# A change to a kernel

A Trainium2 kernel in raw Bass. Each change is traced through the code before it is run; then its result is given, and at the end why.

## The inputs

From the reference program:

~~~python
kernel_name = 'mk_seq_preln_d2_jaxref_r8_5db1d4'
~~~

The reference program's inputs, by name, type and shape:

~~~text
L0_attn_x: float32 [4, 512, 256]
L0_attn_Wq: float32 [256, 256]
L0_attn_bq: float32 [256]
L0_attn_Wkv: float32 [32, 256]
L0_attn_bkv: float32 [32]
L0_ffn_gate_w: float32 [2, 256]
L0_ffn_w_gate: float32 [2, 1024, 256]
L0_ffn_w_up: float32 [2, 1024, 256]
L0_ffn_w_down: float32 [2, 256, 1024]
L1_attn_W_xproj: float32 [48, 256]
L1_attn_W_dt: float32 [256, 32]
L1_attn_b_dt: float32 [256]
L1_attn_A_log: float32 [256, 8]
L1_attn_D_param: float32 [256]
L1_ffn_gate_w: float32 [64, 256]
L1_ffn_w_gate: float32 [64, 256, 176]
L1_ffn_w_up: float32 [64, 256, 176]
L1_ffn_w_down: float32 [64, 176, 256]
L1_ffn_sh_gate: float32 [352, 256]
L1_ffn_sh_up: float32 [352, 256]
L1_ffn_sh_down: float32 [256, 352]
~~~

## The kernel

This version passes the check below. Parts that the changes do not touch are left out, as marked.

~~~python
from contextlib import ExitStack
import concourse.bass as bass
from concourse import mybir
F32 = mybir.dt.float32
U32 = mybir.dt.uint32
I32 = mybir.dt.int32
ALU = mybir.AluOpType
ACT = mybir.ActivationFunctionType
AX = mybir.AxisListType.X
P = 128
B, L, D = 4, 512, 256
N = B * L
# ... lines 13 to 16 left out
FF = 1024
HALF = FF // 512
# ... lines 19 to 22 left out
CHAIN_AT = [0] + [TILE_AT[b] - S0 for b in range(1, B + 1)]
# ... lines 24 to 27 left out
GROUPS = K * NS // GROUP
PER_CHUNK = GROUPS // K
HS_RING = 3
E, CAP, TOPK, F1 = 64, 64, 6, 176
REST = F1 - P
PAIRS = E // 2
# ... lines 34 to 38 left out
FSH = 2 * F1
SH_ROWS = [128, 128, FSH - 256]
XW = D + E
PER_TOKEN = 4
SETS = PER_TOKEN // 2
EMPTY_STEP = CAP + PER_TOKEN
# ... lines 45 to 51 stand in the diff
ROOT = 9
LN = 3 * J + ROOT
AT_DIFF, AT = 5, 10
RT_SEL, RT_DIFF = J + 1, J + 2
RT_OPS = [J + 11, J + 17, J + 23, J + 27]
RT_AT = [sum(RT_OPS[0:b]) for b in range(B + 1)]
# ... lines 58 to 76 left out
def wait_from_one(eng, sem, count):
    if not isinstance(count, int) or count > 0:
        eng.wait_ge(sem, count)
def wait_apart(eng, passed, *waits):
    for sem, value in waits:
        wait_from_one(eng, sem, value)
    if any(not isinstance(v, int) for _, v in waits):
        eng.sem_inc(passed, 1)
def build(nc, x, wq_t, bq, wkv_t, bkv, gate0, wg0_t, wu0_t, wd0_t, wx_t, wdt_t, b_dt, a_log, d_par,
          gate1_t, wgu1, wd1, shg_t, shu_t, shd_t, out):
    with ExitStack() as ctx:
# ... lines 88 to 91 left out
        def sem(name):
            return ctx.enter_context(nc.semaphore(name))
        x_res = sb("x_res", [P, B * J, D])
        ident = sb("ident", [P, P])
        before_me = sb("before_me", [P, P])
        ones = sb("ones", [P, P])
        tok_local = sb("tok_local", [P, J])
        last_slot = sb("last_slot", [P, J])
        tok_value = sb("tok_value", [P, B * J])
# ... lines 101 to 103 left out
        slot_no = sb("slot_no", [E, CAP])
        sum_no = sb("sum_no", [P, PAIRS])
        zeros = sb("zeros", [P, XW])
# ... lines 107 to 111 left out
        big = sb("big", [P, 2 * K * 2 * FF + 2 * 8 * D])
        gu0 = big[:, 0:2 * K * 2 * FF].rearrange("p (e k g f) -> p e k g f", e=2, k=K, g=2)
        dn0 = big[:, 2 * K * 2 * FF:].rearrange("p (e c d) -> p e c d", e=2, c=8)
        front_sizes = dict(front_t=K * S0 * P, xn_f=J * D, xn_t=K * J * P, act_buf=4 * 512, mix=J * D, xs=S0 * D)
        front_area = sb("front_area", [P, sum(front_sizes.values())])
        in_front, start = {}, 0
        for name, size in front_sizes.items():
            in_front[name] = front_area[:, start:start + size]
            start += size
        pair_size = 4 * FSH + 3 * D
# ... lines 122 to 131 left out
        def pair_in(mem, at_gu, at_dn, mem_dn):
            gu1.append(mem[:, at_gu:at_gu + 4 * FSH].rearrange("p (a f) -> p a f", a=4))
            dn1.append((mem_dn[:, at_dn:at_dn + 2 * D], mem_dn[0:2 * REST, at_dn + 2 * D:at_dn + 3 * D]))
        def pairs_in(mem, count):
            for n in range(count):
                pair_in(mem, n * pair_size, n * pair_size + 4 * FSH, mem)
        pairs_in(big, AHEAD_IN_BIG)
        pairs_in(front_area, AHEAD_IN_FRONT)
        pair_in(big, AHEAD_IN_BIG * pair_size, AHEAD_IN_FRONT * pair_size, front_area)
        pairs_in(scan_area, AHEAD_IN_SCAN)
        pair_in(front_weights, 0, AHEAD_IN_SCAN * pair_size, scan_area)
# ... lines 143 to 148 left out
        w_g1 = sb("w_g1", [P, K, E])
        column_sums = sb("column_sums", [P, E])
# ... lines 151 to 169 left out
        slot_idx = sb("slot_idx", [P, B, J], U32)
        slot_w = sb("slot_w", [P, B, J])
        xs_end = front_sizes["front_t"] + 2 * J * D
        xs = [mem.rearrange("p (s d) -> p s d", s=S0) for mem in (in_front["xs"], front_area[:, xs_end - S0 * D:xs_end])]
# ... lines 174 to 191 left out
        sc = sb("sc", [P, J, E])
        sc66 = sb("sc66", [P, J, E + 2])
        sc_s = sb("sc_s", [P, 3, J])
        top = sb("top", [P, J, 8])
        marked = sb("marked", [P, J, E + 2])
        placed = att_s[:].rearrange("p r n -> p (r n)")[:, 0:J * E]
# ... lines 198 to 203 left out
        idx_get, idx_put = (att_s[:].rearrange("p r n -> p (r n)")[:, n:n + PAIRS].bitcast(U32)
                            for n in (J * E, J * E + PAIRS))
        area = bc[:].rearrange("p n l -> p (n l)")
        at = [0]
        def carve(n):
            at[0] += n
            return area[:, at[0] - n:at[0]]
        ids_t = carve(E)
        xg = [carve(XW) for _ in range(ROW_RING)]
        xg_t = carve(2 * K * P).rearrange("p (s k t) -> p s k t", s=2, k=K)
        sig1 = carve(2 * F1).rearrange("p (s f) -> p s f", s=2)
        h1 = carve(2 * (F1 + REST)).rearrange("p (s f) -> p s f", s=2)
        h1_t = carve(4 * P).rearrange("p (s c t) -> p s c t", s=2, c=2)
        pairs_in(carve(pair_size), 1)
# ... lines 218 to 225 stand in the diff
        ssm_ps = ps("ssm_ps")
# ... lines 227 to 238 stand in the diff
        w_attn_loaded = sem("w_attn_loaded")
        w_ffn_loaded = sem("w_ffn_loaded")
        w_ssm_loaded = sem("w_ssm_loaded")
        w_tail_loaded = sem("w_tail_loaded")
        pool_consts = sem("pool_consts")
# ... lines 244 to 298 left out
        gu1_filled = sem("gu1_filled")
        tanh1_ready = sem("tanh1_ready")
        silu1_steps = sem("silu1_steps")
        h1_ready = sem("h1_ready")
        gaps_clear = sem("gaps_clear")
        h1_turned = sem("h1_turned")
# ... lines 305 to 310 stand in the diff
        part_steps = sem("part_steps")
        out_ready = sem("out_ready")
        passed = {e: sem(f"passed_{e}") for e in ("sp", "pool", "pe", "dve")}
        plan = """
            ffn_load.0.0 attn_in.0.0 awake.0.0 attn_turn.0.0 awake.0.1 attn_in.1.0 attn_qkv.0.0 attn_qkv.0.1 attn_in.2.0
            attn_qkv.0.2 awake.0.2 awake.0.3 awake.0.4 attn_qkv.0.3 attn_score.0.0 attn_turn.1.0 awake.0.5 attn_qkv.1.0
# ... lines 317 to 351 left out
        def stage_of(name, batch, part="0"):
            return name, int(batch), int(part)
# ... lines 354 to 374 left out
        def run_pairs(part):
            for p in range(PAIRS):
                part(p)
        block = ctx.enter_context(nc.Block())
        @block.sync
        def _(sp):
# ... lines 381 to 384 left out
            sp.dma_start(x_res[:, 0:J, :], xv[:, 0:J, :]).then_inc(x_loaded[0], 16)
# ... lines 386 to 391 left out
            for b in range(1, B):
                sp.dma_start(x_res[:, b * J:(b + 1) * J, :], xv[:, b * J:(b + 1) * J, :]).then_inc(x_loaded[b], 16)
# ... lines 394 to 415 left out
            def ffn_out(b, _):
                wait_from_one(sp, yt_loaded, b * 16 * J)
                rows = ysorted_dram[b > 0].rearrange("(s p) d -> p s d", p=P)
                at = CHAIN_AT[b]
                if b:
                    sp.wait_ge(ysorted_clear, 16)
                for first, last in ((0, TILES_OF[b] - 1), (TILES_OF[b] - 1, TILES_OF[b])):
                    sp.wait_ge(y_copied, TILE_AT[b] + last)
                    sp.dma_start(rows[:, at + first:at + last, :], xs[b % 2][:, first:last, :]).then_inc(ys_stored, 16)
# ... lines 425 to 433 left out
            def places(b, _):
                wait_apart(sp, passed["sp"], (scores_copied, b + 1))
                sp.dma_start(table[0:N, :].rearrange("(b j p) d -> p b j d", b=B, p=P)[:, b, :, :],
                             xf[:]).then_inc(table_stored, 16)
            def ssm_exp(b, _):
                for j in range(J):
                    sp.dma_start(part_of[b * J + j].rearrange("p (r d) -> p r d", r=PER_TOKEN),
                                 zeros[:, 0:D].unsqueeze(1).broadcast_to([P, PER_TOKEN, D])).then_inc(parts_clear, 16)
            def weights(p):
# ... lines 443 to 456 left out
                else:
                    sp.wait_ge(down1_filled, p - RING + 1)
# ... lines 459 to 469 left out
            sp.wait_ge(pool_consts, 13)
            run(sp, dict(ffn_load=ffn_load, ffn_out=ffn_out, ssm_proj=ssm_proj, ssm_exp=ssm_exp, places=places,
                         weights_ahead=weights_ahead, weights_more=weights_more),
                [(misc, MISCS, ("ssm_proj",))])
            for p in range(RING - 1, PAIRS):
# ... lines 475 to 481 stand in the diff
        def _(pool):
            nc.gpsimd.memset(zeros[:], 0.0).then_inc(pool_consts, 1)
            nc.gpsimd.memset(ones[:], 1.0).then_inc(pool_consts, 1)
            nc.gpsimd.memset(ident[:], 0.0).then_inc(pool_consts, 1)
            pool.wait_ge(pool_consts, 3)
            nc.gpsimd.affine_select(out=ident[:], in_=ident[:], compare_op=ALU.not_equal, fill=1.0, base=0,
                                    pattern=[[-1, P]], channel_multiplier=1).then_inc(pool_consts, 1)
            nc.gpsimd.affine_select(out=before_me[:], in_=ones[:], compare_op=ALU.is_gt, fill=0.0, base=0,
                                    pattern=[[1, P]], channel_multiplier=-1).then_inc(pool_consts, 1)
            for dst, pattern, base, mult in ((tok_local[:], [[P, J]], 0, 1),
                                             (last_slot[:], [[-P, J]], SLOTS - 1, -1),
                                             (tok_value[:], [[-PER_TOKEN * L, B], [-PER_TOKEN * P, J]],
                                              PER_TOKEN * N, -PER_TOKEN),
# ... lines 495 to 498 left out
                                             (sum_no[:], [[0, PAIRS // SETS], [2, SETS]], 0, 0)):
                nc.gpsimd.iota(dst, pattern, base=base, channel_multiplier=mult,
# ... lines 501 to 503 left out
            for i, rows in enumerate(sorted_dram):
                into = rows.rearrange("(s p) d -> p s d", p=P)
                pool.dma_start(into, zeros[:, 0:D].unsqueeze(1).broadcast_to(into.shape)).then_inc(sorted_clear[i], 16)
            into = ysorted_dram[1].rearrange("(s p) d -> p s d", p=P)[:, S0:, :]
            pool.dma_start(into, zeros[:, 0:D].unsqueeze(1).broadcast_to(into.shape)).then_inc(ysorted_clear, 16)
            empty_rows = table[N:TABLE_ROWS, :].rearrange("(a p) d -> p a d", p=P)
            pool.dma_start(empty_rows, zeros[:].unsqueeze(1).broadcast_to(empty_rows.shape)
                           ).then_inc(scratch_clear, 16)
            def route_slots(b, _):
                wait_apart(pool, passed["pool"], (ln_steps[1], (b + 1) * LN), (route_steps, RT_AT[b + 1]))
                pool.wait_ge(sorted_clear[b > 0], 16)
                for j in range(J):
                    pool.indirect_dma_start(sorted_dram[b > 0], bass.IndirectOffsetOnAxis(slot_idx[:, b, j:j + 1], 0),
                                            xn_f[:, j, :], None).then_inc(rows_sorted, 16)
            def ffn_out(b, _):
                wait_apart(pool, passed["pool"], (ys_stored, (b + 1) * 32))
                for j in range(J):
                    pool.indirect_dma_start(xs[b % 2][:, j, :], None, ysorted_dram[b > 0],
                                            bass.IndirectOffsetOnAxis(slot_idx[:, b, j:j + 1], 0)).then_inc(yt_loaded, 16)
            def gates(b, _):
                wait_apart(pool, passed["pool"], (gate_steps, (b + 1) * GT), (ln_steps[3], (b + 1) * LN))
                nc.gpsimd.tensor_copy(xf[:, :, D:XW], sc66[:, :, 0:E]).then_inc(scores_copied, 1)
            def fetch(p):
                pool.indirect_dma_start(xg[p % ROW_RING], None, table,
                                        bass.IndirectOffsetOnAxis(idx_get[:, p:p + 1], 0)
                                        ).then_inc(xg_loaded[p % ROW_RING], 16)
            def tables(b, _):
# ... lines 531 to 533 left out
                pool.wait_ge(parts_clear, 16 * TILES)
                for p in range(ROW_RING):
                    fetch(p)
            run(pool, dict(route_slots=route_slots, ffn_out=ffn_out, gates=gates, tables=tables))
            for p in range(PAIRS):
                pool.wait_ge(yo_halves, 2 * (p + 1))
                if p + ROW_RING < PAIRS:
                    fetch(p + ROW_RING)
                if p >= SETS:
# ... lines 543 to 548 stand in the diff
            expert_of, gu_use, h_use = {}, {}, {}
            def transposes(blocks, *ready):
                slot, use = turn.next()
                wait_apart(pe, passed["pe"], (turn_moved, use - 1), *ready)
                for col, rows, width, src in blocks:
                    mm = pe.transpose(turn_ps[slot][0:width, col:col + rows], src, ident[0:rows, 0:rows])
# ... lines 555 to 565 left out
            def awake(b, _):
# ... lines 567 to 570 left out
                for _ in range(2):
                    pe.matmul(ssm_ps[:, 0:D], ident[:], zeros[:, 0:D], start=True, stop=True)
# ... lines 573 to 576 left out
            def attn_qkv(b, j):
# ... lines 578 to 581 left out
                for k in range(K):
                    mm = pe.matmul(turn_ps[slot][:, 0:QKV], xn_attn_t[:, k, j, :], w_qkv[:, k, :],
                                   start=(k == 0), stop=(k == K - 1))
                mm.then_inc(turn_filled, 1)
            def route_slots(b, _):
# ... lines 587 to 589 left out
                pe.matmul(misc_ps[:, 0:J], before_me[:], rt[:, 6, 0:J], start=True, stop=True)
                pe.matmul(misc_ps[:, J:2 * J], ones[:], rt[:, 6, 0:J], start=True, stop=True).then_inc(misc_filled, 1)
# ... lines 592 to 599 left out
            def ffn(b, s):
                j, half = s // HALF, s % HALF
# ... lines 602 to 604 left out
                for g, bank in ((0, gate_ps[slot]), (1, up_ps[slot])):
                    for k in range(K):
                        mm = pe.matmul(bank[:], xs_t[:, k, j, :],
                                       gu0[:, expert_of[b, j], k, g, half * 512:(half + 1) * 512],
# ... lines 609 to 614 left out
            def ffn_down(b, j):
# ... lines 616 to 618 left out
                for half in range(HALF):
                    for c in range(4):
                        mm = pe.matmul(misc_ps[:, 0:D], h0_t[:, half, c * P:(c + 1) * P],
                                       dn0[:, expert_of[b, j], half * 4 + c, :],
                                       start=(half == 0 and c == 0), stop=(half == HALF - 1 and c == 3))
# ... lines 624 to 627 left out
            def ssm_proj(b, _):
                _, use = misc.next()
                pe.wait_ge(misc_moved, use)
                for k in range(K):
                    mm = pe.matmul(misc_ps[0:R + 2 * NS, :], w_x[:, k, :], y_fm[:, k, :],
                                   start=(k == 0), stop=(k == K - 1))
                mm.then_inc(misc_filled, 1)
                for c in range(K):
                    _, use = misc.next()
                    pe.wait_ge(misc_moved, use)
                    pe.matmul(misc_ps[:], w_dt[:, c * P:(c + 1) * P], x_dbl[0:R, :], start=True, stop=True
                              ).then_inc(misc_filled, 1)
            def ssm_sum(b, g):
# ... lines 641 to 650 left out
                for n in range(GROUP):
                    last = g % PER_CHUNK == PER_CHUNK - 1 and n == GROUP - 1
                    for j in range(J):
                        mm = pe.matmul(ssm_ps[:, tokens[j]], hs[:, g % HS_RING, n, tokens[j]], ident[:],
                                       is_transpose=True, start=False, stop=last, skip_group_check=True)
                mm.then_inc(group_summed, 1)
            def gates_in(b, _):
                pe.wait_ge(w_tail_loaded, 16 * 5)
                if b == B - 1:
                    turn_tiles(x_res[:, b * J:(b + 1) * J, :], J, after_ssm=b)
# ... lines 661 to 664 left out
            def gates(b, _):
                _, use = misc.next()
                pe.wait_ge(misc_moved, use)
                for j in range(J):
                    for k in range(K):
                        turned = back_t if b == B - 1 else gate_t[b]
                        mm = pe.matmul(misc_ps[:, j * E:(j + 1) * E], turned[:, k, j, :], w_g1[:, k, :],
                                       start=(k == 0), stop=(k == K - 1))
                if b == 0:
                    for k in range(K):
                        mm = pe.matmul(misc_ps[:, J * E:(J + 1) * E], ones[:], w_g1[:, k, :],
                                       start=(k == 0), stop=(k == K - 1))
                mm.then_inc(misc_filled, 1)
            def places(b, _):
                transposes([(q * P, P, P, placed[:, q * P:(q + 1) * P]) for q in range(2)], (top_steps, (b + 1) * TOP))
            def shared_mm(b, m):
# ... lines 681 to 683 left out
                for g, bank in ((0, gate_ps[slot]), (1, up_ps[slot])):
# ... lines 685 to 692 left out
            def shared_out(b, h):
# ... lines 694 to 696 left out
                shared_down(misc_ps, h).then_inc(misc_filled, 1)
            def shared_down(bank, h):
                for jj in range(2):
                    for m, rows in enumerate(SH_ROWS):
# ... lines 701 to 711 left out
            def turn_rows(p):
# ... lines 713 to 715 left out
                for k in range(K):
                    mm = pe.transpose(turn_ps[0][:, k * P:(k + 1) * P], xg[slot][:, k * P:(k + 1) * P], ident[:])
# ... lines 718 to 728 left out
            def turn_h1(p):
# ... lines 730 to 734 left out
                pe.transpose(turn_ps[1][:, 0:P], mine[:, 2 * REST:], ident[:])
                pe.transpose(turn_ps[1][0:2 * REST, P:2 * P], mine[:, 0:2 * REST], ident[:]).then_inc(h1_turned, 1)
            def down1(p):
# ... lines 738 to 745 left out
                mm.then_inc(down1_filled, 1)
            def pair(p):
                gate_up1(p)
                if p + 1 < PAIRS:
                    turn_rows(p + 1)
                if p >= 1:
# ... lines 752 to 757 stand in the diff
            turn_h1(PAIRS - 1)
            down1(PAIRS - 2)
# ... lines 760 to 769 stand in the diff
                mm.then_inc(parts_summed, 1)
        @block.scalar
        def _(act):
            act.preload_act_table_set("exp_and_others")
            turn, misc, gu, _ = rings()
            def move_turned(out_ap, of_bank):
                slot, use = turn.next()
                act.wait_ge(turn_filled, use + 1)
                nc.scalar.copy(out_ap, of_bank(turn_ps[slot])).then_inc(turn_moved, 1)
# ... lines 779 to 785 left out
            def attn_qkv(b, j):
# ... lines 787 to 789 left out
                nc.scalar.copy(qkv[:, j, :], turn_ps[slot][:, 0:QKV]).then_inc(turn_moved, 1)
# ... lines 791 to 809 left out
            def ffn_down(b, j):
                _, use = misc.next()
                act.wait_ge(misc_filled, use + 1)
                nc.scalar.copy(xs[b % 2][:, j, :], misc_ps[:, 0:D]).then_inc(misc_moved, 1)
# ... lines 814 to 822 left out
            def ssm_proj(b, _):
# ... lines 824 to 826 left out
                nc.scalar.copy(x_dbl[:], misc_ps[0:R + 2 * NS, :]).then_inc(misc_moved, 1)
                wait_from_one(act, dbu_ready, b * GROUPS)
                for c in range(K):
                    _, use = misc.next()
                    act.wait_ge(misc_filled, use + 1)
                    nc.scalar.activation(sp_z[:, c, :], misc_ps[:], ACT.Identity, bias=bdt_col[:, c:c + 1]
# ... lines 833 to 844 left out
            def ssm_delta(b, _):
                act.wait_ge(dve_consts, 6)
                for i, square in enumerate((soft_s0, soft_s1)):
# ... lines 848 to 880 left out
            def tables(b, _):
                move_turned(ids_t, lambda bank: bank[:, 0:E])
# ... lines 883 to 887 left out
            def move_rows(p):
                act.wait_ge(xg_turned, p + 1)
                nc.scalar.copy(xg_t[:, p % 2, :, :], turn_ps[0][:, 0:K * P].rearrange("p (k t) -> p k t", k=K)
                               ).then_inc(xgt_ready, 1)
            def move_h1(p):
                act.wait_ge(h1_turned, p + 1)
                nc.scalar.copy(h1_t[:, p % 2, :, :], turn_ps[1][:, 0:2 * P].rearrange("p (c t) -> p c t", c=2)
                               ).then_inc(h1t_ready, 1)
            def pair(p):
                act.wait_ge(gu1_filled, p + 1)
                wait_from_one(act, h1_ready, 3 * (p - 1))
                nc.scalar.activation(sig1[:, p % 2, :], gate_ps[p % 2][:, 0:F1], ACT.Tanh, scale=0.5
                                     ).then_inc(tanh1_ready, 1)
                if p + 1 < PAIRS:
                    move_rows(p + 1)
                if p >= 1:
                    move_h1(p - 1)
# ... lines 905 to 911 stand in the diff
        def _(dve):
            turn, misc, gu, silu_ring = rings()
            tt, ts, stt = nc.vector.tensor_tensor, nc.vector.tensor_scalar, nc.vector.scalar_tensor_tensor
            reduce, recip = nc.vector.tensor_reduce, nc.vector.reciprocal
            def wide(ap, n):
                return ap.unsqueeze(2).broadcast_to([P, ap.shape[1], n])
            def norm(n, b, dst):
                s, w, mv = ln_steps[n], ln_w[n], ln_mv[n]
                for j in range(J):
                    nc.vector.bn_stats(ln_st[n][:, j, :], x_res[:, b * J + j, :]).then_inc(s, 1)
# ... lines 922 to 925 left out
                ts(w[:, 0, :], mv[:, :, 1], EPS, None, ALU.add).then_inc(s, 1)
# ... lines 927 to 929 left out
                ts(r.bitcast(I32), v.bitcast(I32), -0.5, float(HALF_EXPONENT), ALU.mult, ALU.add).then_inc(s, 1)
                dve.wait_ge(s, root + 2)
                tt(t, r, r, ALU.mult).then_inc(s, 1)
                dve.wait_ge(s, root + 3)
                tt(t, t, v, ALU.mult).then_inc(s, 1)
                dve.wait_ge(s, root + 4)
                stt(out=t, in0=t, scalar=-10.0 / 3.0, in1=t, op0=ALU.add, op1=ALU.mult).then_inc(s, 1)
                dve.wait_ge(s, root + 5)
                stt(out=r, in0=t, scalar=5.0, in1=r, op0=ALU.add, op1=ALU.mult).then_inc(s, 1)
                dve.wait_ge(s, root + 6)
                tt(t, r, r, ALU.mult).then_inc(s, 1)
                dve.wait_ge(s, root + 7)
                stt(out=t, in0=t, scalar=-0.5 / CUBE ** 3, in1=v, op0=ALU.mult, op1=ALU.mult).then_inc(s, 1)
                dve.wait_ge(s, root + 8)
                stt(out=r, in0=t, scalar=1.5 / CUBE, in1=r, op0=ALU.add, op1=ALU.mult).then_inc(s, 1)
# ... lines 945 to 948 left out
            def apply_norm(n, b, dst, j):
                ts(dst[:, j, 0:D], x_res[:, b * J + j, :], ln_mv[n][:, j, 0:1], ln_w[n][:, 2, j:j + 1],
# ... lines 951 to 958 left out
            def attn_score(b, _):
# ... lines 960 to 964 left out
                tt(qkv, qkv, b_qkv[:].unsqueeze(1).broadcast_to([P, J, QKV]), ALU.add).then_inc(attn_steps, 1)
                dve.wait_ge(attn_steps, b * AT + 1)
                tt(w4, q4, k4, ALU.mult).then_inc(attn_steps, 1)
                dve.wait_ge(attn_steps, b * AT + 2)
                reduce(score, mix.rearrange("p j (h d) -> p (j h) d", h=H), AX, ALU.add).then_inc(attn_steps, 1)
                dve.wait_ge(attn_steps, b * AT + 3)
                reduce(best, score.unsqueeze(2), AX, ALU.max).then_inc(attn_steps, 1)
                dve.wait_ge(attn_steps, b * AT + 4)
                tt(diff, score, best, ALU.subtract).then_inc(attn_steps, 1)
            def attn_add(b, _):
                v4 = qkv[:, :, D + HD:QKV].unsqueeze(2).broadcast_to([P, J, H, HD])
                dve.wait_ge(attn_exp, b + 1)
                reduce(den, ex.unsqueeze(2), AX, ALU.add).then_inc(attn_steps, 1)
# ... lines 978 to 980 left out
                tt(prob, ex, rec, ALU.mult).then_inc(attn_steps, 1)
                dve.wait_ge(attn_steps, b * AT + 8)
                tt(w4, v4, prob.rearrange("p (j h) -> p j h", j=J).unsqueeze(3).broadcast_to([P, J, H, HD]),
                   ALU.mult).then_inc(attn_steps, 1)
                dve.wait_ge(attn_steps, b * AT + 9)
                xb = x_res[:, bass.ds(b * J, J), :]
                tt(xb, xb, mix, ALU.add).then_inc(attn_steps, 1)
                wait_apart(dve, passed["dve"], (attn_steps, (b + 1) * AT))
            def route_gate(b, _):
# ... lines 990 to 993 left out
                if b == 0:
                    dve.wait_ge(w_attn_loaded, 16 * 3)
                    tt(g0_row[:, 1, :], g0_row[:, 1, :], g0_row[:, 0, :], ALU.subtract).then_inc(gap_ready, 1)
# ... lines 997 to 1003 left out
                ts(rt[:, 6, 0:J], gap, 0.0, None, ALU.is_gt).then_inc(s, 1)
                stt(out=rt[:, 2, 0:J], in0=gap, scalar=-1.0, in1=gap, op0=ALU.mult, op1=ALU.min).then_inc(s, 1)
            def route_slots(b, _):
                s = route_steps
                dve.wait_ge(route_exp, b + 1)
                ts(rt[:, 4, 0:J], rt[:, 3, 0:J], 1.0, None, ALU.add).then_inc(s, 1)
# ... lines 1010 to 1013 left out
                nc.vector.tensor_copy(rt[:, 7, :], misc_ps[:, 0:2 * J]).then_inc(misc_moved, 1)
                dve.wait_ge(misc_moved, use + 1)
                nc.vector.tensor_tensor_scan(rt[:, 8, 0:J], ones[:, 0:J], rt[:, 7, J:2 * J], 0.0,
                                             ALU.mult, ALU.add).then_inc(s, 1)
                tt(rt[:, 9, 0:J], rt[:, 7, 0:J], rt[:, 7, J:2 * J], ALU.subtract).then_inc(s, 1)
# ... lines 1019 to 1021 left out
                tt(rt[:, 10, 0:J], rt[:, 6, 0:J], last_slot[:], ALU.mult).then_inc(s, 1)
                dve.wait_ge(s, RT_AT[b] + J + 7)
                tt(rt[:, 11, 0:J], rt[:, 9, 0:J], rt[:, 8, 0:J], ALU.add).then_inc(s, 1)
                dve.wait_ge(s, RT_AT[b] + J + 8)
                tt(rt[:, 12, 0:J], tok_local[:], rt[:, 11, 0:J], ALU.subtract).then_inc(s, 1)
                dve.wait_ge(s, RT_AT[b] + J + 9)
                tt(slot_idx[:, b, :], rt[:, 12, 0:J], rt[:, 10, 0:J], ALU.add).then_inc(s, 1)
                ts(rt_ex[:, b, :], tile_thr[:], rt[0:1, 8, J - 1:J], None, ALU.is_le).then_inc(s, 1)
            def chain_rows(b):
                s, n = route_steps, RT_AT[b] + J + 6
                count, edge0, edge1, tiles0, tiles1 = (rt_sums[:, row, :] for row in range(5))
                def col(of, g):
                    return of[:, g:g + 1]
                rank0, rank1, part = rt[:, 12, 0:J], rt[:, 11, 0:J], rt[:, 5, 0:J]
                before = col(count, b - 1) if b > 1 else 0.0
                dve.wait_ge(s, n)
                stt(out=rank1, in0=rt[:, 9, 0:J], scalar=before, in1=rt[:, 8, 0:J], op0=ALU.add, op1=ALU.add).then_inc(s, 1)
                ts(col(count, b), rt[:, 8, J - 1:J], before, None, ALU.add).then_inc(s, 1)
                dve.wait_ge(s, n + 2)
                below = rt_tiles[:, 0:J * b]
                ts(below, counts_down[:, J * (B - 1 - b):J * (B - 1)], col(count, b), float(P), ALU.is_gt, ALU.mult
                   ).then_inc(s, 1)
                stt(out=rank0, in0=tok_local[:], scalar=float(L * (b - 1)), in1=rank1, op0=ALU.add, op1=ALU.subtract
                    ).then_inc(s, 1)
                dve.wait_ge(s, n + 3)
                reduce(col(edge0, b), below, AX, ALU.add).then_inc(s, 1)
                dve.wait_ge(s, n + 5)
                ts(col(edge1, b), col(edge0, b), -1.0, float(CHAIN_AT[b + 1] * P), ALU.mult, ALU.add).then_inc(s, 1)
                n += 6
                dve.wait_ge(s, n)
                if b > 1:
                    for row in (0, 1):
                        tt(col((tiles0, tiles1)[row], b), col((edge0, edge1)[row], b), col((edge0, edge1)[row], b - 1),
# ... lines 1055 to 1058 left out
                ts(rt_ex[:, b, :], tile_at[:], first0[0:1, b:b + 1], None, ALU.is_ge).then_inc(s, 1)
                row1 = rt[:, 1, 0:J]
                ts(row1, rank1, col(edge0, 1), None, ALU.add).then_inc(s, 1)
                n += 2
                row0 = rank0
                for g in range(1, b):
                    dve.wait_ge(s, n)
                    ts(part, rank1, col(edge1, g), col(tiles0, g + 1), ALU.is_ge, ALU.mult).then_inc(s, 1)
                    dve.wait_ge(s, n + 1)
                    tt(row1, row1, part, ALU.add).then_inc(s, 1)
                    n += 2
                for g in range(1, b):
                    added = rt[:, 5, J:2 * J] if g == 1 else rt[:, 1, J:2 * J]
                    ts(added, rank0, col(edge0, g), col(edge1 if g == 1 else tiles1, g), ALU.is_ge, ALU.mult).then_inc(s, 1)
                n += b - 1
                for g in range(1, b):
                    added = rt[:, 5, J:2 * J] if g == 1 else rt[:, 1, J:2 * J]
                    dve.wait_ge(s, n)
                    tt(row0, row0, added, ALU.add).then_inc(s, 1)
                    n += 1
                dve.wait_ge(s, n)
                tt(row1, row1, row0, ALU.subtract).then_inc(s, 1)
                dve.wait_ge(s, n + 1)
                tt(row1, row1, rt[:, 6, 0:J], ALU.mult).then_inc(s, 1)
                dve.wait_ge(s, n + 2)
                tt(slot_idx[:, b, :], row0, row1, ALU.add).then_inc(s, 1)
# ... lines 1085 to 1098 left out
            def ffn_out(b, _):
                dve.wait_ge(yt_loaded, (b + 1) * 16 * J)
                for j in range(J):
                    xt = x_res[:, b * J + j, :]
# ... lines 1103 to 1108 left out
            def ssm_proj(b, _):
                if b == 0:
                    dve.wait_ge(a_ready, 1)
                    for c in range(K):
                        ts(d_diag[:, c, :], ident[:], d_col[:, c:c + 1], None, ALU.mult).then_inc(diag_ready, 1)
                    ts(a_col[:], a_col[:], -1.0, None, ALU.mult).then_inc(a_ready, 1)
            def ssm_delta(b, _):
                s, done = z_steps, b * ZS
                dve.wait_ge(sp_funcs, b * SF + 3)
                stt(out=delta, in0=soft_t, scalar=1.0, in1=delta, op0=ALU.add, op1=ALU.mult).then_inc(s, 1)
                dve.wait_ge(sp_funcs, b * SF + 4)
                stt(out=soft_t, in0=soft_t, scalar=3.0, in1=sp_e, op0=ALU.add, op1=ALU.mult).then_inc(s, 1)
# ... lines 1121 to 1126 left out
                stt(out=delta, in0=sp_z, scalar=0.0, in1=soft_t, op0=ALU.max, op1=ALU.add).then_inc(s, 1)
            def ssm(b, g):
                c, n0 = g // PER_CHUNK, g % PER_CHUNK * GROUP
                flat = "p n l -> p (n l)"
                buf, at = hs[:, g % HS_RING, :, :], b * GROUPS + g
                if g == 0:
                    dve.wait_ge(bc_loaded, (b + 1) * 16)
                if n0 == 0:
                    dve.wait_ge(z_steps, (b + 1) * ZS)
                    tt(sp_z[:, c, :], delta[:, c, :], y_fm[:, c, :], ALU.mult).then_inc(du_ready, 1)
                    dve.wait_ge(du_ready, b * K + c + 1)
                wait_from_one(dve, group_summed, at - HS_RING + 1)
                tt(buf, sp_z[:, c, :].unsqueeze(1).broadcast_to([P, GROUP, L]), bc[:, n0:n0 + GROUP, :], ALU.mult
                   ).then_inc(dbu_ready, 1)
                dve.wait_ge(da_ready, at * GROUP + GROUP)
                dve.wait_ge(dbu_ready, at + 1)
                nc.vector.tensor_tensor_scan(buf.rearrange(flat), d_a[:, g % 2, :, :].rearrange(flat),
                                             buf.rearrange(flat), 0.0, ALU.mult, ALU.add).then_inc(scanned, 1)
                dve.wait_ge(scanned, at + 1)
                tt(buf, buf, bc[:, NS + n0:NS + n0 + GROUP, :], ALU.mult).then_inc(hc_ready, 1)
            def ssm_add(b, c):
                dve.wait_ge(group_summed, b * GROUPS + (c + 1) * PER_CHUNK)
                xb = x_res[:, b * J:(b + 1) * J, c * P:(c + 1) * P]
                tt(xb, xb, ssm_ps[:].rearrange("p (j d) -> p j d", j=J), ALU.add).then_inc(x_after_ssm, 1)
# ... lines 1151 to 1155 left out
            def gates(b, _):
# ... lines 1157 to 1159 left out
                lg = misc_ps[:, 0:J * E].rearrange("p (j e) -> p j e", j=J)
# ... lines 1161 to 1163 left out
                if b == 0:
                    nc.vector.tensor_copy(column_sums[:], misc_ps[:, J * E:(J + 1) * E]).then_inc(raw_steps, 1)
                    dve.wait_ge(raw_steps, 1)
                reduce(sc_s[:, 0, :], lg, AX, ALU.max).then_inc(s, 1)
                dve.wait_ge(s, b * GT + 1)
                tt(sc[:], lg, wide(sc_s[:, 0, :], E), ALU.subtract).then_inc(misc_moved, 1)
                dve.wait_ge(gate_exp, b + 1)
                shares(b)
            def scores_of_raw(b, lg):
                s, below = gate_steps, att_s[:].rearrange("p r n -> p (r n)")[:, 0:J * E].rearrange("p (j e) -> p j e", j=J)
                for j in range(J):
                    stt(out=below[:, j, :], in0=column_sums[:], scalar=ln_mv[3][:, j, 0:1], in1=lg[:, j, :],
# ... lines 1176 to 1178 left out
                reduce(sc_s[:, 0, :], below, AX, ALU.min).then_inc(s, 1)
                dve.wait_ge(s, b * GT + 1)
                tt(sc[:], wide(sc_s[:, 0, :], E), below, ALU.subtract).then_inc(raw_steps, 1)
# ... lines 1182 to 1185 left out
            def shares(b):
                s = gate_steps
                reduce(sc_s[:, 1, :], sc[:], AX, ALU.add).then_inc(s, 1)
# ... lines 1189 to 1192 left out
                tt(sc66[:, :, 0:E], sc[:], wide(sc_s[:, 2, :], E), ALU.mult).then_inc(s, 1)
                wait_apart(dve, passed["dve"], (s, (b + 1) * GT))
            def places(b, _):
# ... lines 1196 to 1208 left out
                by_half = placed.rearrange("p (q h e) -> p h q e", q=2, h=2)
                for h in range(2):
                    at = b * J + 2 * h
                    stt(out=by_half[:, h, :, :], in0=marked[:, 2 * h:2 * h + 2, 0:E], scalar=-3.0,
                        in1=wide(tok_value[:, at:at + 2], E), op0=ALU.is_equal, op1=ALU.mult).then_inc(s, 1)
            values_turned = {}
            def rounds(b, m):
# ... lines 1216 to 1225 left out
                if last == ROUNDS:
                    nc.vector.tensor_copy(later, keep[CAP:P, ::-1]).then_inc(s, 1)
                    dve.wait_ge(s, b * RD + 2 * ROUNDS + 1)
                    tt(held, keep[0:CAP, :], later, ALU.max).then_inc(s, 1)
# ... lines 1230 to 1232 left out
            def shared_out(b, h):
                _, use = misc.next()
                dve.wait_ge(misc_filled, use + 1)
                xb = x_res[:, bass.ds(b * J + 2 * h, 2), :]
                tt(xb, xb, misc_ps[:].rearrange("p (j d) -> p j d", j=2), ALU.add).then_inc(misc_moved, 1)
            nc.vector.memset(d_a, 0.0).then_inc(dve_consts, 1)
            nc.vector.memset(work[:], 0.0).then_inc(dve_consts, 1)
            nc.vector.memset(sc66[:, :, E:E + 1], -1.0).then_inc(dve_consts, 1)
            nc.vector.memset(sc66[:, :, E + 1:E + 2], -2.0).then_inc(dve_consts, 1)
            for i in range(2):
                nc.vector.memset(soft_col[:, i:i + 1], SOFT_SHIFT[i]).then_inc(dve_consts, 1)
            def tables(b, _):
                stt(out=ids_z, in0=held, scalar=0.0, in1=slot_no[:], op0=ALU.is_equal, op1=ALU.mult
                    ).then_inc(ids_steps, 1)
                dve.wait_ge(ids_steps, 1)
                for half in range(2):
                    stt(out=ids[:, half, :], in0=ids_z, scalar=float(PER_TOKEN * N), in1=held, op0=ALU.add, op1=ALU.subtract
# ... lines 1250 to 1252 left out
                by_pair = ids_t.rearrange("p (n e) -> p n e", e=2)
                for e in range(2):
                    rows = slice(e * CAP, (e + 1) * CAP)
                    stt(out=idx_put[rows, :], in0=by_pair[rows, :, e], scalar=float(e), in1=sum_no[rows, :],
                        op0=ALU.add, op1=ALU.add).then_inc(ids_steps, 1)
                dve.wait_ge(ids_steps, 5)
                ts(idx_get.bitcast(I32), idx_put.bitcast(I32), float(PER_TOKEN * TABLE_ROWS - 1), None, ALU.min
                   ).then_inc(ids_steps, 1)
                dve.wait_ge(ids_steps, 6)
                ts(idx_get, idx_get, 2, None, ALU.logical_shift_right).then_inc(ids_steps, 1)
# ... lines 1263 to 1271 left out
            def weigh(p):
                par, slot, at_yo = p % 2, p % ROW_RING, p % YO_RING
                dve.wait_ge(down1_filled, p + 1)
                wait_from_one(dve, rows_put[at_yo], 16 * (p // YO_RING))
                for e in range(2):
                    rows = slice(e * CAP, (e + 1) * CAP)
                    col = D + e + 2 * p
                    ts(yo[rows, at_yo, :], y_ps[par][rows, 0:D], xg[slot][rows, col:col + 1], None,
                       ALU.mult).then_inc(yo_halves, 1)
            def pair(p):
# ... lines 1282 to 1284 left out
                stt(out=s, in0=s, scalar=1.0, in1=gate_ps[par][:, 0:F1], op0=ALU.add, op1=ALU.mult
                    ).then_inc(silu1_steps, 1)
                dve.wait_ge(silu1_steps, p + 1)
                for rows, first, last, to in ((slice(0, P), REST, F1, 2 * REST), (slice(0, CAP), 0, REST, REST),
                                              (slice(CAP, P), 0, REST, 0)):
                    stt(out=h1[rows, par, to:to + last - first], in0=sig1[rows, par, first:last], scalar=0.5,
# ... lines 1291 to 1296 stand in the diff
            for h in range(2):
                dve.wait_ge(last_filled, h + 1)
                xb = x_res[:, bass.ds((B - 1) * J + 2 * h, 2), :]
# ... lines 1300 to 1314 stand in the diff
    import concourse.bacc as bacc
    from concourse.bass_utils import run_bass_kernel_spmd
    def arr(name, *axes):
        a = np.asarray(inputs[name])
        return np.ascontiguousarray(a.transpose(axes) if axes else a)
    down = arr("L1_ffn_w_down").reshape(PAIRS, 2, F1, D)
    arrays = {
        "x": arr("L0_attn_x").reshape(N, D),
# ... lines 1323 to 1330 left out
        "wgu1": np.ascontiguousarray(np.concatenate(
            [arr(name).reshape(PAIRS, 2 * K, P, F1) for name in ("L1_ffn_w_gate", "L1_ffn_w_up")],
            axis=3)),
        "wd1": np.ascontiguousarray(np.concatenate(
            [np.concatenate([down[:, 0, REST:], down[:, 1, REST:]], axis=2).reshape(PAIRS, -1),
             np.concatenate([down[:, 1, 0:REST], down[:, 0, 0:REST]], axis=1).reshape(PAIRS, -1)], axis=1)),
# ... lines 1337 to 1342 left out
    args.append(nc.dram_tensor("out_rows", (N, D), F32, kind="ExternalOutput").ap())
# ... lines 1344 to 1346 left out
~~~

## The check

Each version is built for the chip and then run in the instruction-level simulator with its race detector on. The run must end, and the outputs must be finite and agree with the reference within bounds. A version can fail by a data race, a semaphore race, a deadlock, NaN or inf, wrong values, a read of memory that it has not written, or a refusal by the build. The simulator fills memory that was never written with NaN and refuses most reads of bytes that still belong to an earlier tile.

## Change 1, to the kernel above

~~~diff
--- before.py
+++ after.py
@@ -45,7 +45,13 @@
 TABLE_ROWS = N + P
 PART_ROWS = PER_TOKEN * N + E * EMPTY_STEP
 YO_RING = 4
+WAKE_LAST = 14
 TILES = B * J
+LATE = TILES // 2
+BY_PE = [*range(LATE, TILES), LATE - 1]
+BY_DVE = [*range(LATE - 1)]
+OUT_ORDER = [i for two in zip(BY_DVE, BY_PE) for i in two] + BY_PE[len(BY_DVE):]
+CLEAR_FROM = PAIRS - LATE - 1
 EPS = 1e-5
 HALF_EXPONENT = 0x5F3759DF
 CUBE = 8.0 / 3.0
@@ -218,8 +224,12 @@
         pairs_in(row_area, 1)
         yo = carve(YO_RING * D).rearrange("p (s d) -> p s d", s=YO_RING)
         part_size = PER_TOKEN * D
-        parts = [mem[:, n * part_size:(n + 1) * part_size] for mem, count in ((big, 8), (front_area, 5), (area, 3))
-                 for n in range(count)]
+        parts = [mem[:, at:at + part_size]
+                 for mem, base, count in ((big, 0, 4), (front_area, 2 * part_size, 4),
+                                          (big, 2 * pair_size, 6), (front_area, 0, 2))
+                 for at in range(base, base + count * part_size, part_size)]
+        reached, reach, late = placed[:, 0:E], placed[:, E:E + 3], placed[:, E + 8:E + 8 + LATE]
+        late_idx = placed[:, E + 16:E + 16 + LATE].bitcast(U32)
         gate_ps = [ps("gate_ps0"), ps("gate_ps1")]
         up_ps = [ps("up_ps0"), ps("up_ps1")]
         turn_ps = [ps("turn_ps0"), ps("turn_ps1")]
@@ -227,12 +237,13 @@
         misc_ps = ps("misc_ps")
         y_ps = [ssm_ps, misc_ps]
         banks = (*gate_ps, *up_ps, *turn_ps, ssm_ps, misc_ps)
-        sum_ps = {i: banks[i // 2][:, 0:D] for i in range(0, TILES, 2)}
+        sum_ps = {i: banks[n % 8][:, n // 8 * D:(n // 8 + 1) * D] for n, i in enumerate(BY_PE)}
         sorted_dram = [nc.dram_tensor(f"sorted_dram{i}", (rows, D), F32).ap() for i, rows in enumerate((SLOTS, CHAIN))]
         ysorted_dram = [nc.dram_tensor(f"ysorted_dram{i}", (rows, D), F32).ap() for i, rows in enumerate((SLOTS, CHAIN))]
         bc_dram = nc.dram_tensor("bc_dram", (2 * NS, L), F32).ap()
         table = nc.dram_tensor("table", (TABLE_ROWS, XW), F32).ap()
         part_rows = nc.dram_tensor("part_rows", (PART_ROWS, D), F32).ap()
+        part_of_token = part_rows[0:PER_TOKEN * N, :].rearrange("(n r) d -> n (r d)", r=PER_TOKEN)
         part_of = part_rows[0:PER_TOKEN * N, :].rearrange("(i p r) d -> i p (r d)", p=P, r=PER_TOKEN)
         x_loaded = [sem(f"x_loaded{b}") for b in range(B)]
         w_qkv_loaded = sem("w_qkv_loaded")
@@ -305,6 +316,9 @@
         h1t_ready = sem("h1t_ready")
         down1_filled = sem("down1_filled")
         yo_halves = sem("yo_halves")
+        reach_steps = sem("reach_steps")
+        reach_turned = sem("reach_turned")
+        late_clear = sem("late_clear")
         rows_put = [sem(f"rows_put{i}") for i in range(YO_RING)]
         part_loaded = [sem(f"part_loaded{i}") for i in range(TILES)]
         parts_summed = sem("parts_summed")
@@ -475,7 +489,7 @@
                 weights(p)
             for put in rows_put:
                 sp.wait_ge(put, 16 * PAIRS // YO_RING)
-            for i in range(TILES):
+            for i in range(LATE):
                 sp.dma_start(parts[i], part_of[i]).then_inc(part_loaded[i], 16)
             sp.wait_ge(out_stored, 16 * TILES)
         @block.gpsimd
@@ -543,6 +557,14 @@
                     pool.wait_ge(rows_put[(p - SETS) % YO_RING], 16 * ((p - SETS) // YO_RING + 1))
                 pool.indirect_dma_start(part_rows, bass.IndirectOffsetOnAxis(idx_put[:, p:p + 1], 0),
                                         yo[:, p % YO_RING, :], None, compute_op=ALU.add).then_inc(rows_put[p % YO_RING], 16)
+            pool.wait_ge(reach_steps, 7)
+            pool.wait_ge(late_clear, LATE)
+            for put in rows_put:
+                pool.wait_ge(put, 16 * PAIRS // YO_RING)
+            for n in range(LATE):
+                pool.indirect_dma_start(parts[LATE + n], None, part_of_token,
+                                        bass.IndirectOffsetOnAxis(late_idx[:, n:n + 1], 0),
+                                        bounds_check=N - 1, oob_is_err=False).then_inc(part_loaded[LATE + n], 16)
         @block.tensor
         def _(pe):
             turn, misc, gu, _ = rings()
@@ -752,6 +774,13 @@
                     turn_h1(p - 1)
                 if p >= 2:
                     down1(p - 2)
+                if p == 5:
+                    pe.wait_ge(reach_steps, 2)
+                    pe.transpose(up_ps[0][0:1, 0:P], reach[:, 0:1], ident[:]).then_inc(reach_turned, 1)
+                if p == 9:
+                    pe.wait_ge(reach_steps, 3)
+                    pe.matmul(up_ps[0][:, P:P + 1], ones[0:1, :], reach[0:1, 1:2], start=True, stop=True
+                              ).then_inc(reach_turned, 1)
             turn_rows(0)
             pe.wait_ge(gu_used, shared_used[B - 1])
             run_pairs(pair)
@@ -760,10 +789,14 @@
             down1(PAIRS - 1)
             for h in range(2):
                 shared_down(up_ps[h], h).then_inc(last_filled, 1)
-            for i in range(0, TILES, 2):
+            for _ in range(WAKE_LAST):
+                pe.matmul(turn_ps[0][:, 0:D], ident[:], zeros[:, 0:D], start=True, stop=True)
+            for n, i in enumerate(BY_PE):
                 pe.wait_ge(part_loaded[i], 16)
-                if banks[i // 2] in up_ps:
+                if banks[n % 8] in up_ps:
                     pe.wait_ge(last_added, 2)
+                if n >= 8:
+                    pe.wait_ge(out_ready, 2 * (n - 8) + 2)
                 for k in range(PER_TOKEN):
                     mm = pe.matmul(sum_ps[i], ident[:], parts[i][:, k * D:(k + 1) * D],
                                    start=(k == 0), stop=(k == PER_TOKEN - 1))
@@ -905,7 +938,7 @@
             move_rows(0)
             run_pairs(pair)
             move_h1(PAIRS - 1)
-            for n, i in enumerate(i0 + half for i0 in range(0, TILES, 2) for half in (1, 0)):
+            for n, i in enumerate(OUT_ORDER):
                 act.wait_ge(out_ready, n + 1)
                 act.dma_start(out[i * P:(i + 1) * P, :], x_res[:, i, :]).then_inc(out_stored, 16)
         @block.vector
@@ -1291,6 +1324,29 @@
                         in1=gate_ps[par][rows, F1 + first:F1 + last], op0=ALU.mult, op1=ALU.mult).then_inc(h1_ready, 1)
                 if p >= 2:
                     weigh(p - 2)
+                if p == 3:
+                    stt(out=reached, in0=ids_t, scalar=float(PER_TOKEN * N), in1=ids_t, op0=ALU.is_lt, op1=ALU.mult
+                        ).then_inc(reach_steps, 1)
+                    dve.wait_ge(reach_steps, 1)
+                    reduce(reach[:, 0:1], reached, AX, ALU.max).then_inc(reach_steps, 1)
+                if p == 7:
+                    dve.wait_ge(reach_turned, 1)
+                    reduce(reach[0:1, 1:2], up_ps[0][0:1, 0:P], AX, ALU.max).then_inc(reach_steps, 1)
+                if p == 11:
+                    dve.wait_ge(reach_turned, 2)
+                    ts(reach[:, 2:3], up_ps[0][:, P:P + 1], -1.0, float(PER_TOKEN * N), ALU.mult, ALU.add
+                       ).then_inc(reach_steps, 1)
+                    dve.wait_ge(reach_steps, 4)
+                    ts(late, tok_value[:, LATE:TILES], reach[:, 2:3], float(N), ALU.is_lt, ALU.mult
+                       ).then_inc(reach_steps, 1)
+                    dve.wait_ge(reach_steps, 5)
+                    stt(out=late, in0=tok_value[:, LATE:TILES], scalar=-1.0 / PER_TOKEN, in1=late, op0=ALU.mult, op1=ALU.add
+                        ).then_inc(reach_steps, 1)
+                    dve.wait_ge(reach_steps, 6)
+                    ts(late_idx, late, float(N), None, ALU.add).then_inc(reach_steps, 1)
+                if CLEAR_FROM <= p < CLEAR_FROM + LATE:
+                    dve.wait_ge(down1_filled, CLEAR_FROM - 1)
+                    nc.vector.memset(parts[LATE + p - CLEAR_FROM], 0.0).then_inc(late_clear, 1)
             run_pairs(pair)
             for p in (PAIRS - 2, PAIRS - 1):
                 weigh(p)
@@ -1300,15 +1356,16 @@
                 tt(xb, xb, up_ps[h][:].rearrange("p (j d) -> p j d", j=2), ALU.add).then_inc(last_added, 1)
             dve.wait_ge(last_added, 2)
             half = part_size // 2
-            for i in range(0, TILES, 2):
-                part, xt = parts[i + 1], x_res[:, i + 1, :]
-                dve.wait_ge(part_loaded[i + 1], 16)
-                tt(part[:, 0:half], part[:, 0:half], part[:, half:2 * half], ALU.add).then_inc(part_steps, 1)
-                dve.wait_ge(part_steps, 2 * (i // 2) + 1)
-                tt(xt, xt, part[:, 0:D], ALU.add).then_inc(part_steps, 1)
-                dve.wait_ge(part_steps, 2 * (i // 2) + 2)
-                tt(xt, xt, part[:, D:2 * D], ALU.add).then_inc(out_ready, 1)
-                dve.wait_ge(parts_summed, i // 2 + 1)
+            for n, i in enumerate(BY_PE):
+                if n < len(BY_DVE):
+                    part, xt = parts[BY_DVE[n]], x_res[:, BY_DVE[n], :]
+                    dve.wait_ge(part_loaded[BY_DVE[n]], 16)
+                    tt(part[:, 0:half], part[:, 0:half], part[:, half:2 * half], ALU.add).then_inc(part_steps, 1)
+                    dve.wait_ge(part_steps, 2 * n + 1)
+                    tt(xt, xt, part[:, 0:D], ALU.add).then_inc(part_steps, 1)
+                    dve.wait_ge(part_steps, 2 * n + 2)
+                    tt(xt, xt, part[:, D:2 * D], ALU.add).then_inc(out_ready, 1)
+                dve.wait_ge(parts_summed, n + 1)
                 tt(x_res[:, i, :], x_res[:, i, :], sum_ps[i], ALU.add).then_inc(out_ready, 1)
 def kernel(**inputs):
     import numpy as np
~~~

### Trace

1. The diff in order.
 - Constants: `WAKE_LAST`, `LATE = TILES // 2`, `BY_PE`, `BY_DVE`, `OUT_ORDER`, `CLEAR_FROM`.
 - `parts` moves to new spans of `big` and `front_area`. `reached`, `reach`, `late` and `late_idx` are views of `placed`.
 - `sum_ps` is keyed by `BY_PE`; `part_of_token` is a new DRAM view.
 - New semaphores: `reach_steps`, `reach_turned`, `late_clear`.
 - SP loads only tiles 0..7. Pool gathers tiles 8..15 with a bounds check.
 - PE gains a transpose at p=5, a matmul at p=9, 14 wake matmuls, and a new sum loop.
 - ACT stores in `OUT_ORDER`.
 - DVE computes the reach at p=3, 7 and 11, clears late parts, and has a new tail loop.

2. Constants. `tok_value` gives 4 tiles per batch (L=512, P=128), so J=4, TILES=16 and LATE=8. `BY_PE`=[8..15, 7] has nine entries and `BY_DVE`=[0..6] seven. `OUT_ORDER` = 0,8,1,9,…,6,14, then 15,7: sixteen distinct tiles. CLEAR_FROM = 32-8-1 = 23.

3. Do the new parts overlap one another? part_size = 1024. Pair size is 4*352+768 = 2176.
 - Parts 0..3: big 0..4096. Parts 8..13: big 4352..10496. Big is 8192+4096 = 12288 wide if K=2 (D=256 over 128).
 - Parts 4..7: front 2048..6144. Parts 14,15: front 0..2048.
 - All sixteen are disjoint. S0 is unprinted; the three inner front fields alone give 1024+1024+2048+1024, and five tiles would make 7680 in all.

4. Does a memset during the loop destroy weights still needed? Big holds five whole pairs (10880) plus exactly 1408 for a split pair, and front holds three if S0 is 5. Parts 8..13 then cover ring slots 2,3,4, and parts 14,15 cover slot 5. `AHEAD_IN_*` and RING are unprinted. The printed calls give 5+3+1+scan+1+1+1 slots; with three pairs in the scan area RING is 15. Then slots 2..5 are last used by pairs 17..20. The DVE line `dve.wait_ge(down1_filled, CLEAR_FROM - 1)` waits for 22, which is down projections 0..21. The guard covers that last use, with one pair to spare. For any p up to 31 the refill `sp.wait_ge(down1_filled, p - RING + 1)` asks for at most 17, and no later load targets slots 2..5. The exact ring size stays unseen, but nothing printed contradicts it.

5. Is the clear itself blocked? At p=23 `weigh(21)` already waits for `down1_filled` 22. PE issues `down1(21)` inside pair 23, after gate_up1(23), so no cycle arises. p=23..30 clears parts 8..15, one increment each, total 8. Pool waits `late_clear, LATE` = 8 before the gathers, so memset and DMA write are ordered.

6. Reach bytes. `placed` is 256 columns of `att_s`; reached is 0..63, reach 64..66, late 72..79, late_idx 80..87. `idx_get` and `idx_put` start at 256, so the live indices survive. Could PE still be reading `placed` for its transposes? That chain goes transposes, rounds, ids, `ids_t`, gathers, pairs, and the p=3 write comes after all of it. `ids_t` is the first carve of `area`, ahead of xg and yo, and stays intact. Lines 198-203 could name other views of `att_s`; they are not printed.

7. Reach arithmetic. `tok_value` is 8192 - 4*token. Kept slots in `ids_t` hold 4*token; empty ones hold 8192 + slot_no, which `is_lt` 8192 turns to 0. The per-partition maximum is transposed into up_ps[0] row 0, reduced to one value M, and broadcast by ones[0:1] against reach[0:1,1:2] (K=1, out [128,1]). reach[:,2] = 8192 - M. The flag `tok_value < 8192 - M` means 4*token > M. late = flag*2048, then -tok_value/4 + late = token - 2048 + flag*2048, then +2048. Index is the token, or token+2048, which exceeds the bound 2047 and is skipped. All integers are below 2^24 and exact. Skipped tokens received no expert row, so the cleared zeros equal what DRAM holds. A token equal to the maximum is not flagged.

8. Reach synchronisation. `reach_steps`: 1 and 2 at p=3, 3 at p=7, 4..7 at p=11, all from DVE. PE waits 2 at p=5 and 3 at p=9. DVE waits `reach_turned` 1 at p=7 and 2 at p=11. Each side's next increment depends on the other side's previous wait, so no count can be met by another increment. Deadlock? DVE pair 3 needs PE only through pair 3, and DVE pair 7 needs `down1(5)` from PE pair 7, both before PE's waits at the ends of pairs 5 and 9. The chain closes forward.

9. up_ps[0] during the loop. The pairs use `gate_ps[p % 2]` for both gate and up, turn_ps for transposes and y_ps for down. The earlier shared use is ended by `pe.wait_ge(gu_used, shared_used[B - 1])`. The second PE write has start=True, but DVE has consumed row 0 under `reach_steps` 3. The later `shared_down(up_ps[h], h)` comes after DVE's p=11 read: DVE waits `reach_steps` 4 before later `h1_ready` increments, on which `turn_h1` depends.

10. Operands. `ts` with a pointer scalar and an immediate already occurs in `chain_rows`. Each PSUM-reading DVE operation has one PSUM input. The PE writes are fp32. GpSimd touches no PSUM. `late_idx` is a U32 view like `idx_get`.

11. Gathers. `part_of_token` starts at row 0 and has 2048 rows of 1024. Pool waits `rows_put` at 16*32/4 = 128 for every ring entry, so all accumulating writes have landed; the Trainium skill's DMA page says only the full completion count orders a dependent DMA. `reach_steps` 7 covers the indices. Each `part_loaded[8+n]` receives a single 16.

12. SP loads parts 0..7 after the same `rows_put` waits, which follow weigh and therefore all down projections. Parts 0..7 touch none of parts 8..15.

13. Wake matmuls write turn_ps[0]; ACT's last read of it, `move_rows(31)`, precedes gate_up1(31) through `xgt_ready` (its wait is in unprinted lines). turn_ps[1] is in the other bank. zeros and ident are constants.

14. Sum banks. n=0..7 use banks 0..7, cols 0:256. Banks 2,3 wait `last_added` 2. Banks 6,7 are y_ps, last read by weigh(30), weigh(31), both before `yo_halves`, `rows_put` and the gathers. n=8 puts tile 7 in bank 0, cols 256:512: does it collide with DVE reading tile 8's sum? `pe.wait_ge(out_ready, 2 * (n - 8) + 2)` waits for 2, which is tile 0 then tile 8 finished, so bank 0 is quiet. The start bit clears only bits already finished with.

15. Tail counts. DVE increments out_ready in order 0,8,1,9,…,6,14,15,7, matching ACT. `part_steps` waits run 2n+1, 2n+2, ending at 14. `parts_summed` reaches 9 and DVE waits 9 last. Every stored tile is finished, and `out_stored` reaches 256.

16. Weighing. The riskiest access is the memset of parts 8..15 over ring slots while pairs still run; `dve.wait_ge(down1_filled, CLEAR_FROM - 1)` closes it for a 15-slot ring. Nothing printed leads to a failure. The forecast is a pass, with the unseen ring size and the skipped-index gather as remaining doubt.

Verdict before the run: it passes the check (chance of passing: 83 in 100).

### Result

The version passed the check. It also gave the right result on a Trainium2 chip.

## Why change 1 passed

A near version failed with a data race:

~~~text
PsumBankConflict: PSUM bank conflict (core 0): PE WRITE(misc_ps) and the earlier DVE READ(misc_ps) both use PSUM bank 7, partitions 0-31, and nothing orders them: the earlier instruction is DVE instruction #1114 and engine PE is only synchronized with DVE instructions through #1111.
[cut]
~~~

From that version to this one:

~~~diff
--- before.py
+++ after.py
@@ -791,9 +791,11 @@
                 shared_down(up_ps[h], h).then_inc(last_filled, 1)
             for _ in range(WAKE_LAST):
-                pe.matmul(misc_ps[:, D:2 * D], ident[:], zeros[:, 0:D], start=True, stop=True)
+                pe.matmul(turn_ps[0][:, 0:D], ident[:], zeros[:, 0:D], start=True, stop=True)
             for n, i in enumerate(BY_PE):
                 pe.wait_ge(part_loaded[i], 16)
                 if banks[n % 8] in up_ps:
                     pe.wait_ge(last_added, 2)
+                if n >= 8:
+                    pe.wait_ge(out_ready, 2 * (n - 8) + 2)
                 for k in range(PER_TOKEN):
                     mm = pe.matmul(sum_ps[i], ident[:], parts[i][:, k * D:(k + 1) * D],
~~~

The easiest place to break was the 14 added wake matmuls: they have no wait of their own, so whatever bank they write must have no reader left.

The near version wrote `misc_ps[:, D:2 * D]`. `misc_ps` is `banks[7]`, the bank in the message, and also `y_ps[1]`, which `weigh(31)` reads. PE issues the wakes straight after `down1(31)` and `shared_down`, and nothing makes it wait for that read. Different columns do not help: the PSUM skill page counts a collision by bank and quadrant, not address. The named DVE read is likely `weigh(31)`'s first half.

The passing line writes `turn_ps[0][:, 0:D]`, bank 4. Its last printed reader is ACT's `move_rows(31)`, before the last pair; the PE wait that orders it lies in left-out lines. After that, bank 4 is read only for the sum of tile 12, which PE itself writes later.

The same edit adds `pe.wait_ge(out_ready, 2 * (n - 8) + 2)`. For n=8 PE writes tile 7's sum into bank 0, columns 256:512; waiting for 2 (tiles 0 and 8 done) keeps it off DVE's read of tile 8's sum. The printed part of the message reports nothing there, and no run of a version with only that wait missing is shown.

The trace in hindsight. Step 13 covers the line that the message bears on, the wake bank's last reader; step 14 covers the other changed line, the `out_ready` wait for n=8. Step 3 is false in "three inner front fields": the four fields `xn_f`, `xn_t`, `act_buf` and `mix` give 1024+1024+2048+1024 = 5120; its 7680 for five tiles is right.

Step 4 inferred a ring of 15 from the printed calls and sizes, with the constants themselves unprinted; 12 slots plus three from the scan area do give 15, and slots 2..5 then end at pair 20. Steps 9 and 13 lean on left-out waits, step 6 on left-out views. The run met no fault at the ring clear or the skipped-index gather, the doubts left open in step 16. Step 16 ranked the clear as riskiest; the near run shows that the wake bank was a real hazard too.

To carry over. When unguarded filler matmuls are added to keep PE busy, find the last reader of the whole PSUM bank they write, under every alias such as `y_ps`, and the wait that puts PE after it; using other columns of the bank gives no protection.
